# A change to a kernel

A Trainium2 kernel in raw Bass. Each change is traced through the code before it is run; then its result is given, and at the end why.

## The inputs

From the reference program:

~~~python
kernel_name = 'mk_conv_preact_d2_conv_nchw128_r4_6f4025'
_drawn_inputs = setup_inputs
def setup_inputs(seed: int=0):
    np.random.seed(seed)
    _w = jnp.asarray
    def _rec_inputs():
        import jax
        import jax.numpy as jnp
        _gk = jax.random.key(seed)
        x = -7.109e-05 + 0.9999 * jax.random.normal(jax.random.fold_in(_gk, 1), (8, 32, 64, 64), jnp.float32)
        return x
    x = _rec_inputs()
    def _L0_conv_setup():
        import jax, jax.numpy as jnp
        import numpy as np
        B, CIN, COUT, NH, M1, M2, H, W = (8, 32, 32, 1, 32, 32, 64, 64)
        HC = COUT // NH
        key = jax.random.key(seed)
        k1, k2, k3 = jax.random.split(key, 3)
        x = jax.random.normal(k1, (B, CIN, H, W), jnp.float32)
        scales = jnp.asarray(0.01 * 2.0 ** np.arange(NH), jnp.float32)
        weight = jax.random.normal(k2, (NH, HC, HC, M1, M2), jnp.float32) * scales[:, None, None, None, None]
        fc_w = jax.random.normal(k3, (COUT, CIN), jnp.float32) * np.float32(np.sqrt(2.0 / (CIN + COUT)))
        fc_b = jnp.zeros((COUT,), jnp.float32)
        return {'x': x, 'weight': weight, 'fc_w': fc_w, 'fc_b': fc_b}
    _L0_conv_all = _L0_conv_setup()
    _L0_conv_in = {k: v for k, v in _L0_conv_all.items() if k in ('weight', 'fc_w', 'fc_b')}
    del _L0_conv_all
    def _L1_conv_setup():
        import jax, jax.numpy as jnp
        from jax import lax
        import numpy as np
        B, CIN, COUT, H, W = (16, 32, 32, 32, 32)
        K_NUM, KH, KW = (16, 3, 3)
        key = jax.random.key(seed)
        k1, k2, k3 = jax.random.split(key, 3)
        x = jax.random.normal(k1, (B, CIN, H, W), dtype=jnp.float32)
        dft_weight = jax.random.normal(k2, (K_NUM, COUT, CIN, KH, KW, 2), dtype=jnp.float32) * 0.1
        ksm_w = jax.random.normal(k3, (K_NUM, CIN), dtype=jnp.float32) * 0.05
        bias = jnp.zeros((COUT,), dtype=jnp.float32)
        fbm_scale = jnp.ones((1, COUT, 1, 1), dtype=jnp.float32)
        return {'x': x, 'dft_weight': dft_weight, 'ksm_w': ksm_w, 'bias': bias, 'fbm_scale': fbm_scale}
    _L1_conv_all = _L1_conv_setup()
    _L1_conv_in = {k: v for k, v in _L1_conv_all.items() if k in ('dft_weight', 'ksm_w', 'bias', 'fbm_scale')}
    del _L1_conv_all
    return {'x': x, 'L0_conv_weight': _L0_conv_in['weight'], 'L0_conv_fc_w': _L0_conv_in['fc_w'], 'L0_conv_fc_b': _L0_conv_in['fc_b'], 'L1_conv_dft_weight': _L1_conv_in['dft_weight'], 'L1_conv_ksm_w': _L1_conv_in['ksm_w'], 'L1_conv_bias': _L1_conv_in['bias'], 'L1_conv_fbm_scale': _L1_conv_in['fbm_scale']}
def setup_inputs(seed=0):
    import zlib
    import numpy as np
    out = dict(_drawn_inputs(seed))
    spreads = {'L0_conv_fc_b': (0.0, 0.1), 'L1_conv_bias': (0.0, 0.1), 'L1_conv_fbm_scale': (1.0, 0.2)}
    factors = {}
    for name, (base, spread) in spreads.items():
        noise = np.random.default_rng([zlib.crc32(name.encode()), seed]).standard_normal(out[name].shape)
        drawn = base * np.exp(spread * noise) if base else spread * noise
        out[name] = jnp.asarray(drawn.astype(out[name].dtype))
    for name, factor in factors.items():
        out[name] = (out[name] * factor).astype(out[name].dtype)
    return out
~~~

## The kernel

This version passes the check below. Parts that the changes do not touch are left out, as marked.

~~~python
from contextlib import ExitStack
import numpy as np
import concourse.bass as bass
from concourse import mybir
F32 = mybir.dt.float32
ALU = mybir.AluOpType
ACT = mybir.ActivationFunctionType
AX_X = mybir.AxisListType.X
B, C, H, W = 8, 32, 64, 64
M1 = 32
NPIX = H * W
EPS = 1e-5
K_NUM = 16
CLIP = 10.0
SLOTS = 3
# ... lines 16 to 28 stand in the diff
NPARAM = P_SCALE_ROW + 32
def constants():
    th = 2 * np.pi / H
    m = np.arange(M1)
    h = np.arange(H)
    out = np.zeros((128, NCONST), np.float64)
    def put(name, a):
        k = 128 * CONSTS.index(name)
        out[:, k:k + 128] = a.reshape(128, 128)
    a = np.zeros((2, H, 2, 2, 8, 4))
    for p in range(2):
        for mg in range(4):
            t = th * np.outer(h, 8 * mg + np.arange(8))
            a[p, :, 0, p, :, mg] = np.cos(t)
            a[p, :, 1, p, :, mg] = -np.sin(t)
    put("fwd_h", a)
    t = th * np.outer(h, m)
    a = np.zeros((2, W, 2, 2, M1))
    a[0, :, 0, 0], a[0, :, 0, 1] = np.cos(t), -np.sin(t)
    a[1, :, 0, 0], a[1, :, 0, 1] = np.sin(t), np.cos(t)
    put("fwd_w", a)
    for name, (fr, fi) in (("inv_re", (np.cos, lambda t: -np.sin(t))), ("inv_im", (np.sin, np.cos))):
        a = np.zeros((2, 8, 4, 2, 2, H))
        for x in range(2):
            for ml in range(8):
                for mg in range(4):
                    t = th * (8 * mg + ml) * h
                    a[x, ml, mg, 0, x] = fr(t)
                    a[x, ml, mg, 1, x] = fi(t)
        put(name, a)
    a = np.zeros((2, 2, M1, 2, W))
    weight = np.where(m == 0, 1.0, 2.0)[:, None] / NPIX
    for y in range(2):
        a[0, y, :, y] = weight * np.cos(th * np.outer(m, h))
        a[1, y, :, y] = -weight * np.sin(th * np.outer(m, h))
    put("inv_w", a)
    put("mean_c", np.tile(np.eye(32), (4, 4)) / NPIX)
    put("eye", np.tile(np.eye(32), (4, 4)))
    a = np.zeros((128, 4, 32))
    for k in range(K_NUM):
        a[k, k % 4] = 1
        out[k, MASKK + k // 4] = 1
# ... lines 71 to 79 stand in the diff
    with ExitStack() as ctx:
        def sb(name, n):
            return ctx.enter_context(nc.sbuf_tensor(name, [128, n], F32))
        def sem(name):
            return ctx.enter_context(nc.semaphore(name))
        cst = sb("cst", NCONST)
        prm = sb("prm", NPARAM)
        x_buf = sb("x_buf", 4 * C * W)
        t_buf = sb("t_buf", 8192)
        y_buf = sb("y_buf", B * UB * WP)
        w_buf = sb("w_buf", B * (UB + 1) * WP)
        bd_buf = sb("bd_buf", 4096)
        q_buf = sb("q_buf", 4096)
        sq_trash, att_diag = q_buf[:, 0:2048], q_buf[:, 2048:2560]
        r_buf = sb("r_buf", 4096)
        taps = sb("taps", 4 * TAP_N)
# ... lines 96 to 103 stand in the diff
        def const(name):
# ... lines 105 to 124 stand in the diff
            return xh[:, k // 2, 8 * (k % 2):8 * (k % 2) + 8]
        def x_squares(k):
            at = 1024 * (k % 2)
            return q_buf[:, at:at + 1024].rearrange("p (c q w) -> p c q w", q=2, w=W)
        mixed = q_buf[:].rearrange("p (nl b ml g) -> p nl b ml g", nl=8, b=B, ml=8)
        r_modes = r_buf[:].rearrange("p (g o y n) -> p g o y n", g=2, y=2, o=32)
# ... lines 131 to 137 stand in the diff
        g2 = {k: st2[:, 48 + 8 * i:56 + 8 * i].rearrange("p (g b) -> p g b", g=2) for i, k in enumerate(names)}
        rd1, rsum = st2[:, 136:137], st2[:, 137:138]
        soft = sb("soft", 2 * 32)
        scale_row = prm[:, P_SCALE_ROW:P_SCALE_ROW + 32]
        scale_in = sb("scale_in", 32)
        slot = [ctx.enter_context(nc.psum_tensor(f"slot{i}", [128, 1024], F32)) for i in range(SLOTS)]
        small = ctx.enter_context(nc.psum_tensor("small", [128, 512], F32))
# ... lines 145 to 151 stand in the diff
        xb_in = [sem(f"xb_in{b}") for b in range(B)]
        stored = [sem(f"stored{k}") for k in range(2)]
        f1_done = sem("f1_done"); stat_done = sem("stat_done"); f2_done = sem("f2_done")
        mix_done = sem("mix_done"); fc_done = sem("fc_done"); i1_done = sem("i1_done")
        i2_done = sem("i2_done"); sum_done = sem("sum_done"); logits_done = sem("logits_done")
        spread_done = sem("spread_done"); agg_done = sem("agg_done")
        conv_done = sem("conv_done"); bias_done = sem("bias_done")
        sq_ready = sem("sq_ready"); y_act = sem("y_act"); std_ready = sem("std_ready")
        mixed_ready = sem("mixed_ready"); r_act = sem("r_act"); t_act = sem("t_act")
        sq2_ready = sem("sq2_ready"); std2_ready = sem("std2_ready"); exp_ready = sem("exp_ready")
        w1_ready = sem("w1_ready"); out_act = sem("out_act")
        y_dve = sem("y_dve"); sq_used = sem("sq_used"); mixed_dve = sem("mixed_dve")
        var_ready = sem("var_ready"); bd_ready = sem("bd_ready"); fcd_ready = sem("fcd_ready")
        r_dve = sem("r_dve"); t_dve = sem("t_dve"); xa_ready = sem("xa_ready"); out_dve = sem("out_dve")
        kern_ready = sem("kern_ready")
        var2_ready = sem("var2_ready"); pool_ready = sem("pool_ready"); mdiag_ready = sem("mdiag_ready")
        sigmoid_ready = sem("sigmoid_ready"); num_ready = sem("num_ready"); ksum_ready = sem("ksum_ready")
# ... lines 169 to 175 stand in the diff
        users += [("fc", k) for k in range(4)]
        users += [("i1", k) for k in range(5)] + [("i2", k) for k in range(4)]
        users += [("i1", k) for k in range(5, 8)] + [("i2", k) for k in range(4, 8)]
        users += [("conv", b) for b in range(B)]
        slot_of = {}
        for u in users:
            slot_of[u] = len(slot_of) % SLOTS
        slot_of.update({("f1", k): 2 for k in range(8)})
        slot_of.update({("f2", k): k for k in range(3)})
        slot_of.update({("mix", k): k % 3 for k in range(4)})
        first = users.index(("fc", 0))
# ... lines 187 to 193 stand in the diff
                 "conv": lambda k: [(out_act, k + 1), (out_dve, k + 1)]}
        def take_slot(pe, user):
            before = [u for u in users[:users.index(user)] if slot_of[u] == slot_of[user]]
            if before:
                stage, k = before[-1]
                for s, v in freed[stage](k):
                    pe.wait_ge(s, v)
            return slot[slot_of[user]]
        def f2_bank(k, xx):
            if k == 3:
                return (aggp, small)[xx][:]
            return slot[slot_of["f2", k]][:, 512 * xx:512 * xx + 512]
        def mixed_part(ml, xx):
            ps = slot[slot_of["mix", ml]][:, 512 * xx:512 * xx + 512]
            return mixed[:, :, :, 4 * xx + ml, :], ps.rearrange("p (nl b g) -> p nl b g", nl=8, b=B)
        def turned(k, half, g):
            dst = r_modes[:, g].rearrange("p o y (nq nl) -> p y nq o nl", nq=4)[:, :, :, :, 2 * k + half]
            c0 = 512 * half + 256 * g
            return dst, slot[slot_of["fc", k]][:, c0:c0 + 256].rearrange("p (y q o) -> p y q o", y=2, q=4)
        def columns(k, side):
# ... lines 214 to 227 stand in the diff
            sp.dma_start(cst[:, 0:128], consts[:, 0:128]).then_inc(fwd_h_in, 16)
            for k in range(8):
# ... lines 230 to 247 stand in the diff
            for n, b in enumerate((0, 2, 1, 3, 4, 6, 5, 7)):
                sp.wait_ge(xa_ready, 4 * (n // 2 + 1))
                sp.dma_start(xb[0:64, b, 1:UB + 1, 1:W + 1], xa[64:128, b, :, 1:W + 1]).then_inc(xb_in[b], 16)
                sp.dma_start(xb[64:128, b, 0:UB, 1:W + 1], xa[0:64, b, :, 1:W + 1]).then_inc(xb_in[b], 16)
            for b in range(B):
                sp.wait_ge(out_act, b + 1)
                parts = 2 if b == B - 1 else 1
                for n in range(parts):
                    if n == parts - 1:
                        sp.wait_ge(out_dve, b + 1)
                    us = slice(UB // parts * n, UB // parts * (n + 1))
                    for j in range(4):
                        sp.dma_start(out[b].rearrange("c (u j) w -> j c u w", j=4)[j, :, us],
                                     ost[32 * j:32 * j + 32, b % 2].rearrange("c (u w) -> c u w", w=W)[:, us]
                                     ).then_inc(stored[b % 2], 16)
            sp.wait_ge(stored[0], 16 * 4 * (B // 2))
# ... lines 264 to 278 stand in the diff
                nonlocal steps
                steps += 1
                ins.then_inc(pool, 1)
                gp.wait_ge(pool, steps)
            def tt(o, p, q, op):
                step(nc.gpsimd.tensor_tensor(o, p, q, op))
            def scaled(o, p, f):
                step(nc.gpsimd.tensor_scalar(o, p, f, None, ALU.mult))
            def n3(t):
                return dft_t[:, t, :].rearrange("p (u k) -> p u k", u=3)
            for z in range(2):
                tt(n3(z), a[:, z, 1], a[:, z, 2], ALU.add)
                tt(n3(2 + z), a[:, z, 1], a[:, z, 2], ALU.subtract)
            for z in range(2):
                tt(dft_v[:, z, :, 0], a[:, z, 0], n3(z), ALU.add)
# ... lines 294 to 296 left out
            for z in range(2):
                tt(n3(z), n3(z), a[:, z, 0], ALU.add)
            assert steps == DFT_READ
            for z, first, second in ((0, ALU.subtract, ALU.add), (1, ALU.add, ALU.subtract)):
                tt(dft_v[:, z, :, 1], n3(z), n3(3 - z), first)
                tt(dft_v[:, z, :, 2], n3(z), n3(3 - z), second)
            re, im = dft_v[:, 0], dft_v[:, 1]
            def row(kh):
                return tap[:, :, 3 * kh:3 * kh + 3, :].rearrange("p k t i -> p t k i")
            def by_kernel(t):
                return t.rearrange("p v (k i) -> p v k i", k=4)
            tt(n3(0), re[:, 1], re[:, 2], ALU.add)
            tt(n3(1), im[:, 1], im[:, 2], ALU.subtract)
            tt(row(0), by_kernel(re[:, 0]), by_kernel(n3(0)), ALU.add)
            scaled(n3(2), n3(0), -0.5)
            scaled(n3(1), n3(1), SIN60)
            tt(n3(3), n3(2), re[:, 0], ALU.add)
            tt(row(1), by_kernel(n3(3)), by_kernel(n3(1)), ALU.subtract)
            tt(row(2), by_kernel(n3(3)), by_kernel(n3(1)), ALU.add)
            nc.gpsimd.memset(tap_n[:, :, 288:289], 3.0).then_inc(taps_ready, 1)
        @block.scalar
        def _(act):
# ... lines 319 to 352 stand in the diff
                    act.activation(*turned(k, 0, g), ACT.Copy).then_inc(r_act, 1)
            def copy_t(k):
# ... lines 355 to 362 stand in the diff
                act.wait_ge(xa_ready, 2 * k + 2)
                for y in range(2):
                    if n >= 1:
                        act.wait_ge(sq2_ready, 2 * n - 1 + y)
                    act.activation(sq_trash[:, 512 * y:512 * y + 512].rearrange("p (u w) -> p u w", u=8),
                                   xa[:, 4 * g + 2 * y + x, 8 * half:8 * half + 8, 1:W + 1], ACT.Square,
                                   accum_out=part[:, g, 1, 2 * y + x, half:half + 1]).then_inc(sq2_ready, 1)
# ... lines 370 to 372 left out
            def softmax(g):
                z = soft[0:K_NUM, 32 * g:32 * g + 32]
                act.wait_ge(logits_done, g + 1)
                act.activation(z[:, 0:4], small[0:K_NUM, 64:68], ACT.Exp, scale=-1.0 / NPIX).then_inc(exp_ready, 1)
                act.wait_ge(sigmoid_ready, g + 1)
                act.activation(z[:, 12:16], z[:, 8:12], ACT.Exp).then_inc(exp_ready, 1)
            def weights(g):
                act.wait_ge(kern_ready, g + 1)
                kt = kern[:, 576:864]
                for i in range(4):
                    for kh in range(3):
                        j = kh + 1
                        act.activation(conv_w[1][32 * j:32 * j + 32, 96 * (4 * g + i):96 * (4 * g + i) + 96],
                                       kt[32 * i:32 * i + 32, 96 * kh:96 * kh + 96], ACT.Copy).then_inc(w1_ready, 1)
# ... lines 387 to 412 left out
            for b in range(2, B):
                out_copy(b)
        @block.vector
        def _(v):
            done = 0
            def chain(ins):
                nonlocal done
                done += 1
                ins.then_inc(dve, 1)
                v.wait_ge(dve, done)
# ... lines 423 to 453 stand in the diff
                k, xx = divmod(n, 2)
                z = f2_bank(k, xx).rearrange("p (b r n) -> p n b r", r=2, b=B)
                rstd = rstd1.unsqueeze(1).unsqueeze(3).broadcast_to([128, M1, B, 2])
                v.wait_ge(f2_done, n + 1)
                if n >= 2:
# ... lines 459 to 466 stand in the diff
                                                         op0=ALU.mult, op1=ALU.mult))
# ... lines 468 to 482 stand in the diff
                                    mask4.unsqueeze(2).broadcast_to([128, 4, 32]),
# ... lines 484 to 491 stand in the diff
                    nc.vector.tensor_copy(*turned(k, 1, g)).then_inc(r_dve, 1)
            def copy_t(k):
# ... lines 494 to 501 stand in the diff
                v.wait_ge(i2_done, k + 1)
                ps = slot[slot_of["i2", k]][:].rearrange("p (u y w) -> p u y w", u=8, y=2)
                for y in range(2):
                    b = 4 * g + 2 * y + x
                    us = slice(8 * half, 8 * half + 8)
                    nc.vector.scalar_tensor_tensor(
                        out=xa[:, b, us, 1:W + 1], in0=ps[:, :, y, :], scalar=mean1[:, b:b + 1],
                        in1=xr[:, b, us, :], op0=ALU.subtract, op1=ALU.add,
                        accum_out=part[:, g, 0, 2 * y + x, half:half + 1]).then_inc(xa_ready, 1)
            def bcast(ap, *shape):
                whole = list(ap.shape) + list(shape)
                for _ in shape:
                    ap = ap.unsqueeze(len(ap.shape))
                return ap.broadcast_to(whole)
            def row_sums(g):
                v.wait_ge(xa_ready, 8 * (g + 1))
                chain(nc.vector.tensor_reduce(g2["rowsum"][:, g], part[:, g, 0], AX_X, ALU.add))
            def variance(g):
                mean, msq = avg[:, g, 0], avg[:, g, 1]
                v.wait_ge(sum_done, g + 1)
                chain(nc.vector.tensor_reduce(avg[:, g], small[:, 32:48].rearrange("p (s b h) -> p s b h", s=2, b=4),
                                              AX_X, ALU.add))
                chain(nc.vector.tensor_tensor(g2["t"][:, g], mean, mean, ALU.mult))
                nc.vector.scalar_tensor_tensor(out=g2["var"][:, g], in0=msq, scalar=EPS, in1=g2["t"][:, g],
                                               op0=ALU.add, op1=ALU.subtract).then_inc(var2_ready, 1)
            def pooled(g):
# ... lines 528 to 531 left out
                nc.vector.tensor_tensor(g2["pool"][:, g], g2["centred"][:, g], g2["rstd"][:, g], ALU.mult).then_inc(pool_ready, 1)
            def scales(g):
                nc.vector.tensor_tensor(g2["mdiag"][:, g], avg[:, g, 0], mask4, ALU.mult).then_inc(mdiag_ready, 1)
                chain(nc.vector.tensor_tensor(g2["rdiag"][:, g], g2["rstd"][:, g], mask4, ALU.mult))
                chain(nc.vector.tensor_reduce(rd1, g2["rdiag"][:, g], AX_X, ALU.add))
                chain(nc.vector.scalar_tensor_tensor(out=g2["const"][:, g], in0=mean1[:, 4 * g:4 * g + 4],
                                                     scalar=bconst[:, 0:1], in1=avg[:, g, 0], op0=ALU.add, op1=ALU.add))
# ... lines 539 to 544 left out
            def by_group(g):
                z = soft[0:K_NUM, 32 * g:32 * g + 32]
                v.wait_ge(exp_ready, 2 * g + 2)
                nc.vector.tensor_tensor(z[:, 16:32].rearrange("p (k b) -> p k b", k=4),
                                        z[:, 12:16].unsqueeze(1).broadcast_to([K_NUM, 4, 4]),
                                        cst[0:K_NUM, MASKK:MASKK + 4].unsqueeze(2).broadcast_to([K_NUM, 4, 4]),
                                        ALU.mult).then_inc(num_ready, 1)
            def attention(g):
                v.wait_ge(spread_done, g + 1)
                nc.vector.tensor_tensor(
                    att_diag.rearrange("p (k b o) -> p k b o", b=4, k=4),
                    small[:, 128:144].rearrange("p (k b) -> p k b", k=4).unsqueeze(3).broadcast_to([128, 4, 4, 32]),
                    eye32.unsqueeze(1).unsqueeze(1).broadcast_to([128, 4, 4, 32]), ALU.mult).then_inc(att_ready, 1)
            def kernels(g):
# ... lines 559 to 569 left out
                nc.vector.tensor_tensor(kt[:, 128:160], kt[:, 128:160], eye32, ALU.add).then_inc(kern_ready, 1)
                v.wait_ge(kern_ready, g + 1)
                for i in range(4):
                    for kh in range(3):
                        at = 96 * (4 * g + i)
                        nc.vector.tensor_copy(conv_w[0][32 * kh:32 * kh + 32, at:at + 96],
                                              kt[32 * i:32 * i + 32, 96 * kh:96 * kh + 96]).then_inc(w0_ready, 1)
                nc.vector.tensor_reduce(ks, kt.rearrange("p (t o) -> p o t", t=9), AX_X, ALU.add).then_inc(ksum_ready, 1)
# ... lines 578 to 584 left out
            def bias_total(g):
                v.wait_ge(bias_done, g + 1)
                nc.vector.tensor_tensor(g2["btot"][:, g], g2["const"][:, g], small[:, 160:164],
                                        ALU.subtract).then_inc(bias_ready, 1)
            def out_copy(b):
# ... lines 590 to 594 left out
                nc.vector.tensor_scalar(ost[:, b % 2, 512:1024], slot[slot_of["conv", b]][:, 512:1024],
                                        g2["btot"][:, b // 4, b % 4:b % 4 + 1], None, ALU.add).then_inc(out_dve, 1)
# ... lines 597 to 631 left out
            out_copy(2)
            bias_total(1)
            for b in range(3, B):
                out_copy(b)
        @block.tensor
# ... lines 637 to 663 stand in the diff
                for b in (2 * s, 2 * s + 1):
                    col = 64 * b
                    for h in range(2):
                        f = 4 * ml + 2 * h
                        last = pe.matmul(ps[64 * h:64 * h + 64, col:col + 64],
                                         y_rows[:, b, f:f + 2, :].rearrange("w g c -> w (g c)"), const("fwd_w")[:, 0:64],
                                         start=True, stop=True)
# ... lines 671 to 689 stand in the diff
                pe.wait_ge(bd_act, 2 * (ml + 1))
                pe.wait_ge(modes_in[ml], 16)
                for xx in range(2):
                    for nl in range(8):
                        col = 512 * xx + 64 * nl
# ... lines 695 to 701 stand in the diff
                for half in range(2):
                    for bb in range(4):
                        last = pe.matmul(ps[:, 512 * half + 128 * bb:512 * half + 128 * bb + 128],
                                         mixed[:, 2 * k + half, 2 * bb:2 * bb + 2].rearrange("p b m g -> p (b m g)"),
                                         fc_diag[:], start=True, stop=True)
                    last.then_inc(fc_done, 1)
            def i1(k):
                ps = take_slot(pe, ("i1", k))
                g, c0 = k // 4, 8 * (k % 4)
                for i in range(8):
                    for ri, matrix in ((0, "inv_re"), (1, "inv_im")):
                        last = pe.matmul(ps[64 * ri:64 * ri + 64, 128 * i:128 * i + 128],
                                         r_modes[:, g, c0 + i].rearrange("p y n -> p (y n)"), const(matrix),
                                         start=True, stop=True)
                    if k == 7 and i == 3:
                        last.then_inc(i1_done, 1)
                last.then_inc(i1_done, 1)
            def i2(k, bank):
                ps = take_slot(pe, ("i2", k)) if bank == 0 else slot[slot_of["i2", k]]
                g, x, u0 = k // 4, (k // 2) % 2, 8 * (k % 2)
                for u in range(4 * bank, 4 * bank + 4):
                    h = 4 * (u0 + u)
                    last = pe.matmul(ps[:, 128 * u:128 * u + 128],
                                     t_rows[:, g, x, h:h + 4, :].rearrange("p j c -> p (j c)"), const("inv_w"),
                                     start=True, stop=True)
                if bank == 1:
                    last.then_inc(i2_done, 1)
# ... lines 729 to 739 left out
            def spread(g):
# ... lines 741 to 743 left out
            def aggregate(g):
                pe.wait_ge(att_ready, g + 1)
                if g == 0:
                    pe.wait_ge(taps_ready, 1)
                for kg in range(4):
                    last = pe.matmul(aggp[:, 0:TAP_N], att_diag[:, 128 * kg:128 * kg + 128], tap_n[:, kg],
                                     start=(kg == 0), stop=(kg == 3))
                last.then_inc(agg_done, 1)
            def mean_through_kernels(g):
                pe.wait_ge(ksum_ready, g + 1)
                pe.wait_ge(mdiag_ready, g + 1)
                for j in range(4):
                    last = pe.matmul(small[32 * j:32 * j + 32, 160:164], kern[:, 864:896], g2["mdiag"][:, g],
                                     start=True, stop=True)
                last.then_inc(bias_done, 1)
            def conv(b, half):
                if half == 0:
                    g = b // 4
                    if b % 4 == 0:
                        pe.wait_ge(w_zero, 2)
# ... lines 764 to 768 left out
                ps = slot[slot_of["conv", b]]
                u0 = 8 * half
                for kw in range(3):
                    for j, (r, src, u) in enumerate(((1, xb, u0), (0, xa, u0), (1, xa, u0), (0, xb, u0 + 1))):
                        last = pe.matmul(ps[32 * j:32 * j + 32, 512 * half:512 * half + 512], cw[r][:, b, kw, :],
                                         src[:, b, u:u + 8, kw:kw + W], start=(kw == 0), stop=(kw == 2))
                last.then_inc(conv_done, 1)
            pe.wait_ge(fwd_h_in, 16)
# ... lines 777 to 793 stand in the diff
                mix(ml)
# ... lines 795 to 802 stand in the diff
            for k in range(4):
                i1(k)
            pe.wait_ge(r_act, 8)
            pe.wait_ge(r_dve, 8)
# ... lines 807 to 846 left out
def kernel(**inputs):
# ... lines 848 to 855 left out
    arrays = {"x": array("x"), "w_modes": np.ascontiguousarray(modes), "dft_w": array("L1_conv_dft_weight"),
              "params": np.tile(params, (4, 1)), "consts": constants()}
# ... lines 858 to 863 left out
~~~

## The check

Each version is built for the chip and then run in the instruction-level simulator with its race detector on. The run must end, and the outputs must be finite and agree with the reference within bounds. A version can fail by a data race, a semaphore race, a deadlock, NaN or inf, wrong values, a read of memory that it has not written, or a refusal by the build. The simulator fills memory that was never written with NaN and refuses most reads of bytes that still belong to an earlier tile. The race detector takes semaphore waits and drains, with what follows from them, as order. Queue order serves between TensorE's matmuls and transposes, except in the row-tile case below; on another engine it does not order a compute instruction's write after an earlier compute instruction's read, whatever the distance. It also counts as data races, when nothing orders them, two engines on one PSUM bank and 32-partition quadrant, reads included; two matmuls from different row tiles of one tiling mode into one bank and quadrant; and two Pool instructions in which different Q7 cores both read or both write the same 16 partitions, the cores being counted from each operand's start partition. A wait on an engine's compute instruction covers its earlier compute instructions. Most reads of SBUF or PSUM bytes last written under another tensor's name are refused, padding included.

## Change 1, to the kernel above

~~~diff
--- before.py
+++ after.py
@@ -16,13 +16,12 @@
 WP = W + 2
 UB = 16
 SIN60 = float(np.sqrt(3.0) / 2)
-CONSTS = ["fwd_h", "fwd_w", "inv_re", "inv_im", "inv_w", "mean_c", "eye", "spread"]
+CONSTS = ["fwd_h", "fwd_w", "pick", "inv_re", "inv_im", "inv_w", "mean_c", "eye", "spread"]
+EPS1 = 128 * CONSTS.index("pick") + 96
+LATE = 128 * CONSTS.index("inv_re")
 MASK4 = 128 * len(CONSTS)
-HALF2 = MASK4 + 4
-MASKK = HALF2 + 2
-ONE = MASKK + 4
-EPS1 = ONE + 1
-NCONST = EPS1 + 1
+MASKK = MASK4 + 4
+NCONST = MASKK + 4
 TAP_N = 9 * 32 + 1
 DFT_READ = 12
 P_FC, P_KSM, P_FCB, P_BIAS, P_SCALE, P_SCALE_ROW = 0, 32, 48, 49, 50, 51
@@ -71,9 +70,10 @@
     put("spread", a)
     for j in range(4):
         out[32 * j:32 * j + 32, MASK4 + j] = 1
-    for p in range(2):
-        out[64 * p:64 * p + 64, HALF2 + p] = 1
-    out[:, ONE] = 1
+    a = np.zeros((4, 32, 128))
+    for c in range(32):
+        a[:, c, [c, 32 + c, 64 + 2 * (c // 2), 65 + 2 * (c // 2)]] = 1 / NPIX
+    put("pick", a)
     out[:, EPS1] = EPS
     return out.astype(np.float32)
 def spectral_then_attention_conv(nc, x, w_modes, dft_w, params, consts, out):
@@ -96,8 +96,8 @@
         conv_w = [sb(f"conv_w{r}", B * 3 * 32) for r in range(2)]
         fc_diag = sb("fc_diag", 128)
         row_sq = sb("row_sq", 8 * 16)[:].rearrange("p (s c q) -> p s c q", s=4, q=2)
-        stat1 = sb("stat1", 8 * 6)
-        sq_wide = sb("sq_wide", B * 32)[:].rearrange("p (b c x) -> p b c x", b=B, c=16)
+        stat1 = sb("stat1", 8 * 7)
+        ones_re, ones_par, picked = sb("ones_re", 128), sb("ones_par", 128), sb("picked", 96)
         bconst = sb("bconst", 2)
         kern = sb("kern", 3 * 288 + 32)
         st2 = sb("st2", 160)
@@ -105,20 +105,19 @@
             k = 128 * CONSTS.index(name)
             return cst[:, k:k + 128]
         mask4 = cst[:, MASK4:MASK4 + 4]
-        ones2 = cst[:, HALF2:HALF2 + 2]
-        one = cst[:, ONE:ONE + 1]
         eye32 = const("eye")[:, 0:32]
         xh = x_buf[:].rearrange("p (s c q w) -> p s c q w", s=4, c=16, q=2)
         xr = x_buf[:].rearrange("p (b u w) -> p b u w", b=B, u=UB)
         t_rows = t_buf[:].rearrange("p (g x h c) -> p g x h c", g=2, x=2, c=C)
         dft_sb = t_buf[:, 0:2304]
-        dft_v = t_buf[:, 4096:6400].rearrange("p (r u v k) -> p r u v k", r=2, u=3, v=3)
-        dft_t = t_buf[:, 6400:6400 + 4 * 384].rearrange("p (t n) -> p t n", t=4)
+        dft_v = bd_buf[:, 0:2304].rearrange("p (r u v k) -> p r u v k", r=2, u=3, v=3)
+        dft_t = bd_buf[:, 2304:2304 + 4 * 384].rearrange("p (t n) -> p t n", t=4)
         y_rows = y_buf[:, 0:8192].rearrange("p (b f c) -> p b f c", b=B, c=C)
         xa = y_buf[:].rearrange("p (b u w) -> p b u w", b=B, u=UB)
         xb = w_buf[:].rearrange("p (b u w) -> p b u w", b=B, u=UB + 1)
         modes = w_buf[:, 0:8192].rearrange("p (ml n xo) -> p ml n xo", xo=64, ml=4)
-        bd = [t[:].rearrange("p (g x n b r) -> p g x n b r", n=M1, x=2, b=B, g=4) for t in (bd_buf, r_buf)]
+        bd = [t.rearrange("p (g x n b r) -> p g x n b r", n=M1, x=2, b=B, g=4)
+              for t in (bd_buf[:], r_buf[:], x_buf[:, 0:4096], x_buf[:, 4096:8192])]
         zn = [t_buf[:, at:at + 512].rearrange("p (n b r) -> p n b r", n=M1, b=B) for at in (2304, 2816)]
         ost = bd_buf[:, 0:2048].rearrange("p (s n) -> p s n", s=2)
         def x_part(k):
@@ -131,7 +130,7 @@
         tap_n = taps[:].rearrange("p (k n) -> p k n", k=4)
         tap = tap_n[:, :, 0:288].rearrange("p k (t i) -> p k t i", t=9)
         cw = [t[:].rearrange("p (b k o) -> p b k o", b=B, k=3) for t in conv_w]
-        mean1, var1, std1, rstd1, dc1, tmp1 = (stat1[:, 8 * k:8 * k + 8] for k in range(6))
+        mean1, var1, std1, rstd1, dc1, tmp1, msq1 = (stat1[:, 8 * k:8 * k + 8] for k in range(7))
         part = st2[:, 0:32].rearrange("p (g s b h) -> p g s b h", g=2, s=2, b=4)
         avg = st2[:, 32:48].rearrange("p (g s b) -> p g s b", g=2, s=2)
         names = ["rowsum", "var", "std", "rstd", "pool", "mdiag", "rdiag", "btot", "t", "centred", "const"]
@@ -145,7 +144,7 @@
         aggp = ctx.enter_context(nc.psum_tensor("aggp", [128, 512], F32))
         fwd_h_in = sem("fwd_h_in"); cst_in = sem("cst_in"); prm_in = sem("prm_in")
         fwd_w_in = sem("fwd_w_in")
-        xh_in = [sem(f"xh_in{k}") for k in range(8)]
+        xh_in = [sem(f"xh_in{k}") for k in range(16)]
         modes_in = [sem(f"modes_in{k}") for k in range(4)]
         xr_in = [sem(f"xr_in{k}") for k in range(4)]
         dft_in = sem("dft_in")
@@ -169,7 +168,7 @@
         bias_ready = sem("bias_ready")
         att_ready = sem("att_ready"); w0_ready = sem("w0_ready"); pads_ready = sem("pads_ready")
         dve = sem("dve_done")
-        wide_ready = sem("wide_ready"); zn_ready = sem("zn_ready"); bd_act = sem("bd_act")
+        ones_ready = sem("ones_ready"); zn_ready = sem("zn_ready"); bd_act = sem("bd_act")
         bd_zero = sem("bd_zero"); w_zero = sem("w_zero"); pool = sem("pool_done"); taps_ready = sem("taps_ready")
         users = [("f2", 0), ("f2", 1)] + [("f1", k) for k in range(8)] + [("f2", 2)]
         users += [("mix", k) for k in range(4)]
@@ -187,7 +186,7 @@
         slot_of.update({u: (slot_of["f2", 2] + n) % SLOTS for n, u in enumerate(users[first:])})
         freed = {"f1": lambda k: [(y_act, k + 1), (y_dve, k + 1)],
                  "f2": lambda k: [(bd_ready, 2 * (k + 1))],
-                 "mix": lambda k: [(mixed_ready, k + 1), (mixed_dve, k + 1)],
+                 "mix": lambda k: [(mixed_dve, 2 * k + 2)] if k < 3 else [(mixed_ready, 1), (mixed_dve, 7)],
                  "fc": lambda k: [(r_act, 2 * (k + 1)), (r_dve, 2 * (k + 1))],
                  "i1": lambda k: [(t_act, k + 1), (t_dve, k + 1)],
                  "i2": lambda k: [(xa_ready, 2 * (k + 1))],
@@ -214,14 +213,14 @@
             g, c0 = k // 4, 8 * (k % 4)
             return (t_rows[:, g, :, :, c0 + 4 * side:c0 + 4 * side + 4],
                     slot[slot_of["i1", k]][:, 512 * side:512 * side + 512].rearrange("p (c x h) -> p x h c", c=4, x=2))
-        def y_part(k, half):
-            s, c0 = k // 2, 16 * (k % 2) + 8 * half
-            return (y_rows[:, 2 * s:2 * s + 2, :, c0:c0 + 8],
-                    slot[slot_of["f1", k]][:, 512 * half:512 * half + 512].rearrange("p (q c f) -> p q f c", q=2, c=8))
+        def y_part(k, q):
+            s, c0 = k // 2, 16 * (k % 2)
+            return (y_rows[:, 2 * s + q, :, c0:c0 + 16],
+                    slot[slot_of["f1", k]][:, 512 * q:512 * q + 512].rearrange("p (c f) -> p f c", c=16))
         def load_rows(eng, k, q):
             b, c0 = 2 * (k // 2) + q, 16 * (k % 2)
             eng.dma_start(x_part(k)[:, :, q, :], x[b, c0:c0 + 16].rearrange("(c x) h w -> (x h) c w", x=2)
-                          ).then_inc(xh_in[k], 16)
+                          ).then_inc(xh_in[2 * k + q], 16)
         block = ctx.enter_context(nc.Block())
         @block.sync
         def _(sp):
@@ -230,18 +229,19 @@
                 for q in range(2):
                     load_rows(sp, k, q)
                 if k == 1:
-                    sp.dma_start(cst[:, 128:192], consts[:, 128:192]).then_inc(fwd_w_in, 16)
-                    sp.dma_start(cst[:, 256:NCONST], consts[:, 256:NCONST]).then_inc(cst_in, 16)
+                    sp.dma_start(cst[:, 128:EPS1 + 1], consts[:, 128:EPS1 + 1]).then_inc(fwd_w_in, 16)
             for ml in range(4):
                 sp.dma_start(modes[:, ml].rearrange("p n xo -> p (n xo)"), w_modes[:, ml]).then_inc(modes_in[ml], 16)
-                if ml == 0:
-                    sp.dma_start(dft_sb.rearrange("p (k n) -> p k n", k=4),
-                                 dft_w.rearrange("(kg kl) o i kh kw z -> (kl o) kg (i kh kw z)", kg=4)).then_inc(dft_in, 16)
+                if ml == 1:
+                    sp.dma_start(cst[:, LATE:NCONST], consts[:, LATE:NCONST]).then_inc(cst_in, 16)
+            sp.dma_start(dft_sb.rearrange("p (k n) -> p k n", k=4),
+                         dft_w.rearrange("(kg kl) o i kh kw z -> (kl o) kg (i kh kw z)", kg=4)).then_inc(dft_in, 16)
             sp.dma_start(prm[:], params).then_inc(prm_in, 16)
             sp.wait_ge(f1_done, 16)
-            sp.wait_ge(sq_ready, 8)
-            sp.wait_ge(mix_done, 6)
+            sp.wait_ge(sq_ready, 9)
             for b in (0, 2, 1, 3, 4, 6, 5, 7):
+                if b in (0, 4):
+                    sp.wait_ge(mix_done, 6 if b == 0 else 8)
                 for j in range(4):
                     sp.dma_start(xr[32 * j:32 * j + 32, b],
                                  x[b].rearrange("c (u j) w -> j c u w", j=4)[j]).then_inc(xr_in[2 * (b // 4) + b % 2], 16)
@@ -264,15 +264,27 @@
             sp.wait_ge(stored[1], 16 * 4 * (B // 2 + 1))
         @block.gpsimd
         def _(gp):
+            for n, (ap, value) in enumerate(((ones_re[:], 0.0), (ones_re[0:64], 1.0), (ones_par[:], 0.0),
+                                             (ones_par[0:64, 0:128:2], 1.0), (ones_par[64:128, 1:128:2], 1.0))):
+                nc.gpsimd.memset(ap, value).then_inc(ones_ready, 1)
+                gp.wait_ge(ones_ready, n + 1)
             nc.gpsimd.memset(bd_buf[:], 0.0).then_inc(bd_zero, 1)
+            gp.wait_ge(bd_zero, 1)
             nc.gpsimd.memset(r_buf[:], 0.0).then_inc(bd_zero, 1)
-            nc.gpsimd.wait_ge(bd_zero, 2)
+            gp.wait_ge(bd_zero, 2)
             nc.gpsimd.memset(conv_w[0][96:128, :], 0.0).then_inc(w_zero, 1)
             gp.wait_ge(w_zero, 1)
             nc.gpsimd.memset(conv_w[1][0:32, :], 0.0).then_inc(w_zero, 1)
+            gp.wait_ge(w_zero, 2)
+            gp.wait_ge(f1_done, 16)
+            gp.wait_ge(sq_ready, 9)
+            gp.wait_ge(bd_ready, 1)
+            nc.gpsimd.memset(x_buf[:, 0:4096], 0.0).then_inc(bd_zero, 1)
+            gp.wait_ge(bd_zero, 3)
+            nc.gpsimd.memset(x_buf[:, 4096:8192], 0.0).then_inc(bd_zero, 1)
+            gp.wait_ge(bd_zero, 4)
             gp.wait_ge(dft_in, 16)
-            gp.wait_ge(bd_ready, 1)
-            gp.wait_ge(w_zero, 2)
+            gp.wait_ge(mix_done, 2)
             a = dft_sb.rearrange("p (k u v z) -> p z v u k", u=3, v=3, z=2)
             steps = 0
             def step(ins):
@@ -319,34 +331,37 @@
             def copy_y(k):
                 act.wait_ge(f1_done, 2 * k + 1)
                 act.activation(*y_part(k, 0), ACT.Copy).then_inc(y_act, 1)
-            for k in range(8):
-                act.wait_ge(xh_in[k], 32)
+            def square_x(k, *qs):
+                sq, src = x_squares(k), x_part(k)
+                for q in qs:
+                    act.wait_ge(xh_in[2 * k + q], 16)
+                if len(qs) == 1:
+                    sq, src = sq[:, :, qs[0]], src[:, :, qs[0]]
                 if k >= 2:
                     act.wait_ge(sq_used, k - 1)
-                act.activation(x_squares(k), x_part(k), ACT.Square).then_inc(sq_ready, 1)
+                act.activation(sq, src, ACT.Square).then_inc(sq_ready, 1)
+            for k in range(7):
+                square_x(k, 0, 1)
                 copy_y(k)
+            square_x(7, 0)
+            square_x(7, 1)
+            copy_y(7)
             act.wait_ge(var_ready, 1)
             act.activation(std1, var1, ACT.Sqrt, bias=cst[:, EPS1:EPS1 + 1]).then_inc(std_ready, 1)
             def blocks(n):
                 k, xx = divmod(n, 2)
                 act.wait_ge(zn_ready, n + 1)
                 if k >= 2:
-                    act.wait_ge(mix_done, 2 * (k - 1))
+                    act.wait_ge(bd_zero, k + 1)
                 for g in range(1, 4):
                     ps = slice(32 * g, 32 * g + 32)
-                    ins = act.activation(bd[k % 2][ps, g, xx], zn[n % 2][ps], ACT.Copy)
+                    ins = act.activation(bd[k][ps, g, xx], zn[n % 2][ps], ACT.Copy)
                 ins.then_inc(bd_act, 1)
-            def copy_mixed(ml):
-                act.wait_ge(mix_done, 2 * ml + 1)
-                act.activation(*mixed_part(ml, 0), ACT.Copy).then_inc(mixed_ready, 1)
             act.wait_ge(bd_zero, 2)
-            for n in range(6):
+            for n in range(8):
                 blocks(n)
-            copy_mixed(0)
-            blocks(6)
-            blocks(7)
-            for ml in range(1, 4):
-                copy_mixed(ml)
+            act.wait_ge(mix_done, 7)
+            act.activation(*mixed_part(3, 0), ACT.Copy).then_inc(mixed_ready, 1)
             for k in range(4):
                 act.wait_ge(fc_done, 2 * k + 1)
                 for g in range(2):
@@ -355,8 +370,6 @@
                 act.wait_ge(i1_done, k + 1)
                 if k == 0:
                     act.wait_ge(pool, DFT_READ)
-                if k == 4:
-                    act.wait_ge(taps_ready, 1)
                 act.activation(*columns(k, 0), ACT.Copy).then_inc(t_act, 1)
             def squares(k, n):
                 g, x, half = k // 4, (k // 2) % 2, k % 2
@@ -423,31 +436,32 @@
             def copy_y(k):
                 v.wait_ge(f1_done, 2 * k + 2)
                 nc.vector.tensor_copy(*y_part(k, 1)).then_inc(y_dve, 1)
-            def sum_squares(k):
-                v.wait_ge(sq_ready, k + 1)
-                nc.vector.tensor_reduce(row_sq[:, k // 2, 8 * (k % 2):8 * (k % 2) + 8], x_squares(k), AX_X,
-                                        ALU.add).then_inc(sq_used, 1)
-            def widen(s):
-                v.wait_ge(sq_used, 2 * s + 2)
-                nc.vector.tensor_tensor(
-                    sq_wide[:, 2 * s:2 * s + 2],
-                    row_sq[:, s].rearrange("p c q -> p q c").unsqueeze(3).broadcast_to([128, 2, 16, 2]),
-                    ones2.unsqueeze(1).unsqueeze(1).broadcast_to([128, 2, 16, 2]), ALU.mult).then_inc(wide_ready, 1)
+            def sum_squares(k, q=None):
+                sq, dst = x_squares(k), row_sq[:, k // 2, 8 * (k % 2):8 * (k % 2) + 8]
+                if q is not None:
+                    sq, dst = sq[:, :, q], dst[:, :, q]
+                v.wait_ge(sq_ready, k + 1 + (q or 0))
+                nc.vector.tensor_reduce(dst, sq, AX_X, ALU.add).then_inc(sq_used, 1)
+            def pick(s):
+                v.wait_ge(stat_done, s + 1)
+                chain(nc.vector.tensor_tensor(picked[:], small[:, 96 * s:96 * s + 96], const("pick")[:, 0:96], ALU.mult))
+                nc.vector.tensor_reduce(msq1[:, 2 * s:2 * s + 2], picked[:, 64:96].rearrange("p (c q) -> p q c", q=2),
+                                        AX_X, ALU.add)
+                chain(nc.vector.tensor_reduce(mean1[:, 2 * s:2 * s + 2], picked[:, 0:64].rearrange("p (b c) -> p b c", b=2),
+                                              AX_X, ALU.add))
             for k in range(7):
                 sum_squares(k)
                 copy_y(k)
-                if k == 1:
-                    v.wait_ge(cst_in, 16)
-                if k % 2:
-                    widen(k // 2)
-            sum_squares(7)
+                if k == 2:
+                    v.wait_ge(fwd_w_in, 16)
+                if k in (3, 5, 6):
+                    pick(k // 2 - 1 if k < 6 else 2)
+            sum_squares(7, 0)
+            sum_squares(7, 1)
             copy_y(7)
-            widen(3)
-            v.wait_ge(stat_done, 1)
-            chain(nc.vector.tensor_scalar(mean1, small[:, 0:8], 1.0 / NPIX, None, ALU.mult))
+            pick(3)
             chain(nc.vector.tensor_tensor(tmp1, mean1, mean1, ALU.mult))
-            nc.vector.scalar_tensor_tensor(out=var1, in0=small[:, 8:16], scalar=1.0 / NPIX, in1=tmp1, op0=ALU.mult,
-                                           op1=ALU.subtract).then_inc(var_ready, 1)
+            nc.vector.tensor_tensor(var1, msq1, tmp1, ALU.subtract).then_inc(var_ready, 1)
             v.wait_ge(std_ready, 1)
             chain(nc.vector.reciprocal(rstd1, std1))
             def operand(n):
@@ -459,8 +473,8 @@
                     v.wait_ge(bd_act, n - 1)
                 nc.vector.tensor_tensor(zn[n % 2], z, rstd, ALU.mult).then_inc(zn_ready, 1)
                 if k >= 2:
-                    v.wait_ge(mix_done, 2 * (k - 1))
-                ins = nc.vector.tensor_tensor(bd[k % 2][0:32, 0, xx], z[0:32], rstd[0:32], ALU.mult)
+                    v.wait_ge(bd_zero, k + 1)
+                ins = nc.vector.tensor_tensor(bd[k][0:32, 0, xx], z[0:32], rstd[0:32], ALU.mult)
                 if n == 0:
                     chain(ins)
                     chain(nc.vector.scalar_tensor_tensor(out=dc1, in0=mean1, scalar=float(NPIX), in1=rstd1,
@@ -468,15 +482,10 @@
                     dc = bd[0][0:32, 0, 0, 0, :, 0]
                     ins = nc.vector.tensor_tensor(dc, dc, dc1[0:32], ALU.subtract)
                 ins.then_inc(bd_ready, 1)
-            def copy_mixed(ml):
-                v.wait_ge(mix_done, 2 * ml + 2)
-                nc.vector.tensor_copy(*mixed_part(ml, 1)).then_inc(mixed_dve, 1)
             v.wait_ge(bd_zero, 2)
-            for n in range(6):
+            for n in range(8):
                 operand(n)
-            copy_mixed(0)
-            operand(6)
-            operand(7)
+            v.wait_ge(cst_in, 16)
             v.wait_ge(prm_in, 16)
             nc.vector.tensor_tensor(fc_diag[:].rearrange("p (q o) -> p q o", q=4),
                                     prm[:, P_FC:P_FC + 32].unsqueeze(1).broadcast_to([128, 4, 32]),
@@ -484,8 +493,11 @@
                                     ALU.mult).then_inc(fcd_ready, 1)
             chain(nc.vector.tensor_tensor(bconst[:, 0:1], prm[:, P_BIAS:P_BIAS + 1], prm[:, P_SCALE:P_SCALE + 1], ALU.mult))
             chain(nc.vector.tensor_tensor(bconst[:, 0:1], bconst[:, 0:1], prm[:, P_FCB:P_FCB + 1], ALU.add))
-            for ml in range(1, 4):
-                copy_mixed(ml)
+            for ml in range(4):
+                for xx in range(2):
+                    if (ml, xx) != (3, 0):
+                        v.wait_ge(mix_done, 2 * ml + xx + 1)
+                        nc.vector.tensor_copy(*mixed_part(ml, xx)).then_inc(mixed_dve, 1)
             for k in range(4):
                 v.wait_ge(fc_done, 2 * k + 2)
                 for g in range(2):
@@ -494,8 +506,6 @@
                 v.wait_ge(i1_done, k + 1 if k < 7 else 9)
                 if k == 0:
                     v.wait_ge(pool, DFT_READ)
-                if k == 4:
-                    v.wait_ge(taps_ready, 1)
                 nc.vector.tensor_copy(*columns(k, 1)).then_inc(t_dve, 1)
             def add_x(k):
                 g, x, half = k // 4, (k // 2) % 2, k % 2
@@ -637,27 +647,23 @@
         def _(pe):
             def f1(k):
                 ps = slot[slot_of["f1", k]]
-                pe.wait_ge(xh_in[k], 32)
-                for half in range(2):
+                for q in range(2):
+                    pe.wait_ge(xh_in[2 * k + q], 16)
                     if k:
-                        pe.wait_ge((y_act, y_dve)[half], k)
-                    for q in range(2):
-                        for i in range(4):
-                            col = 512 * half + 256 * q + 64 * i
-                            for ri in range(2):
-                                last = pe.matmul(ps[64 * ri:64 * ri + 64, col:col + 64], x_part(k)[:, 4 * half + i, q, :],
-                                                 const("fwd_h")[:, 64 * ri:64 * ri + 64], start=True, stop=True)
+                        pe.wait_ge((y_act, y_dve)[q], k)
+                    for i in range(8):
+                        col = 512 * q + 64 * i
+                        for ri in range(2):
+                            last = pe.matmul(ps[64 * ri:64 * ri + 64, col:col + 64], x_part(k)[:, i, q, :],
+                                             const("fwd_h")[:, 64 * ri:64 * ri + 64], start=True, stop=True)
                     last.then_inc(f1_done, 1)
-            def first_sums(s):
-                pe.wait_ge(wide_ready, s + 1)
-                for b in (2 * s, 2 * s + 1):
-                    for g in range(4):
-                        pe.matmul(small[32 * g:32 * g + 32, b:b + 1], y_rows[:, b, 0, :], ones2[:, 0:1], start=True, stop=True)
-                    for g in range(4):
-                        last = pe.matmul(small[32 * g:32 * g + 32, 8 + b:9 + b], sq_wide[:, b].rearrange("p c x -> p (c x)"),
-                                         one, start=True, stop=True)
-                if s == 3:
-                    last.then_inc(stat_done, 1)
+            def sums(s):
+                pe.wait_ge(y_act, 2 * s + 2)
+                pe.wait_ge(y_dve, 2 * s + 2)
+                pe.matmul(small[:, 96 * s:96 * s + 64], ones_re[:], y_rows[:, 2 * s:2 * s + 2, 0, :], start=True, stop=True)
+                pe.wait_ge(sq_used, 2 * s + 2 if s < 3 else 9)
+                pe.matmul(small[:, 96 * s + 64:96 * s + 96], ones_par[:], row_sq[:, s].rearrange("p c q -> p (c q)"),
+                          start=True, stop=True).then_inc(stat_done, 1)
             def f2_part(k, xx, s):
                 ps = f2_bank(k, xx)
                 ml = 4 * xx + k
@@ -671,19 +677,16 @@
                 if s == 3:
                     last.then_inc(f2_done, 1)
             def f2(k):
-                if k < 3:
+                if k == 2:
                     take_slot(pe, ("f2", k))
                 for xx in range(2):
                     if (k, xx) == (3, 1):
                         pe.wait_ge(bd_ready, 1)
                     for s in range(4):
                         f2_part(k, xx, s)
-            def pair(s):
-                pe.wait_ge(y_act, 2 * s + 2)
-                pe.wait_ge(y_dve, 2 * s + 2)
-                f2_part(0, 0, s)
-                f2_part(0, 1, s)
-                first_sums(s)
+            def pair(k, s):
+                f2_part(k, 0, s)
+                f2_part(k, 1, s)
             def mix(ml):
                 ps = take_slot(pe, ("mix", ml))
                 pe.wait_ge(bd_ready, 2 * (ml + 1))
@@ -695,7 +698,7 @@
                         for nq in range(4):
                             n = 8 * nq + nl
                             last = pe.matmul(ps[32 * nq:32 * nq + 32, col:col + 64], modes[:, ml, n, 32 * xx:32 * xx + 32],
-                                             bd[ml % 2][:, :, xx, n].rearrange("p g b r -> p b g r"), start=True, stop=True)
+                                             bd[ml][:, :, xx, n].rearrange("p g b r -> p b g r"), start=True, stop=True)
                     last.then_inc(mix_done, 1)
             def fc(k):
                 ps = take_slot(pe, ("fc", k))
@@ -777,17 +780,23 @@
             for k in range(3):
                 f1(k)
             pe.wait_ge(fwd_w_in, 16)
-            pe.wait_ge(cst_in, 16)
-            pair(0)
+            pe.wait_ge(ones_ready, 5)
+            sums(0)
+            pair(0, 0)
             f1(3)
             f1(4)
-            pair(1)
+            sums(1)
+            pair(0, 1)
             f1(5)
             f1(6)
-            pair(2)
+            sums(2)
+            pair(0, 2)
             f1(7)
-            pair(3)
-            f2(1)
+            for s in range(3):
+                pair(1, s)
+            sums(3)
+            pair(0, 3)
+            pair(1, 3)
             f2(2)
             f2(3)
             for ml in range(4):
@@ -795,8 +804,9 @@
             pe.wait_ge(fcd_ready, 1)
             for k in range(4):
                 if k == 0:
-                    pe.wait_ge(mixed_ready, 4)
-                    pe.wait_ge(mixed_dve, 4)
+                    pe.wait_ge(mixed_ready, 1)
+                    pe.wait_ge(mixed_dve, 7)
+                    pe.wait_ge(cst_in, 16)
                 fc(k)
             pe.wait_ge(r_act, 7)
             pe.wait_ge(r_dve, 7)
~~~

### Trace

1. Hunks in order.
 - Constants: "pick" inserted at 256, EPS1=352, LATE=384, MASK4=1152, MASKK=1156, NCONST=1160; HALF2 and ONE removed.
 - `constants()`: pick matrix written.
 - Buffers: `ones_re`, `ones_par`, `picked`, `msq1` added, `sq_wide` gone; `dft_v`/`dft_t` move to bd_buf; `bd` has four operands, two in x_buf.
 - Semaphores: `xh_in` 16, `ones_ready`; `freed["mix"]` altered.
 - `y_part` is split by q; `load_rows` increments per q.
 - Sync: constants behind fwd_h loaded in two parts, xr loads wait on mix_done 6 and 8.
 - Pool: five ones memsets, two x_buf memsets, wait on mix_done 2.
 - Scalar: square 7 in halves, blocks 0..7, one mixed copy; taps wait removed.
 - Vector: `sum_squares` halves, `pick(s)` on bank `small`, operands 0..7, seven mixed copies; taps wait removed.
 - Tensor: f1 by q, `sums(s)` into `small`, f2(0) and f2(1) interleaved, mix on bd[ml], fc waits.

2. Constants. The load that raises fwd_w_in covers columns 128..352: fwd_w, pick 256..351 and EPS1=352. `put("pick", a)` comes before `out[:, EPS1] = EPS`, so the epsilon survives. The late load covers 384..1159. Columns 353..383 are never loaded and no printed line reads them (`const("pick")[:, 0:96]`). Vector waits fwd_w_in at k=2, before pick(0) at k=3. Scalar reads EPS1 after var_ready, which follows that wait.

3. Values of the sums. For f=0 the real rows are partitions 0..63, so `ones_re` gives the sum over w for 2×32 columns on all 128 rows. Row 32j+c picks columns c and 32+c, scaled by 1/NPIX, giving mean1. `ones_par` gives even rows x=0 and odd rows x=1; row m picks 64+2*(c//2)+q, where the channel is 2c'+x. The means of squares match the channel. Widths: 96*3+96=384 of 512 columns.

4. f1 and y_part. f1(k) q writes bank q of slot 2 in 8 blocks of 64 columns, each (x, f), so columns are channel*32+f. `"p (c f) -> p f c"` with c=16 gives [128,32,16], equal to the destination. Before overwriting, bank 0 waits y_act k and bank 1 y_dve k, the engines that read those banks. f1_done is 2k+1 after q=0, as `copy_y` expects. Closed.

5. Squares. sq_ready counts 1..7 for k=0..6, then 8 and 9. Vector waits k+1+q, so 8 and 9. `square_x(7, ..)` waits sq_used 6, the release of k=5's buffer half. `sums(3)` waits sq_used 9, both halves. Closed.

6. x_buf as operands. Pool waits f1_done 16 and sq_ready 9, the last readers of x, then zeroes 0..4095 (bd_zero 3) and 4096..8191 (bd_zero 4). operand and blocks with k=2 wait 3, with k=3 wait 4. xr[0..3] overlays bd[2] and waits mix_done 6; xr[4..7] overlays bd[3] and waits 8. Each closes.

7. DFT scratch in bd_buf. Pool waits mix_done 2, the last read of bd[0]. Could `ost` overwrite scratch in use? Convolution output follows agg_done, and `aggregate(0)` waits taps_ready, incremented after every Pool step. t_buf past 4096 no longer holds scratch, so the removed taps wait protects nothing; dft_sb at 0..2303 is still guarded by `wait_ge(pool, DFT_READ)`.

8. Pool memsets. Each of the five is followed by `gp.wait_ge(ones_ready, n + 1)`, so overlapping writes, including those starting at partition 64, are ordered. PE waits 5.

9. f2 order. s==3 increments come in order (0,0),(0,1),(1,0),(1,1), matching operand n's wait on n+1. pair(1, 0..2) reads y already waited for by sums(0..2). f2(0) and f2(1) have no earlier user in slots 0 and 1.

10. Bank `small`. Question: can sums(s+1) write it while pick(s) reads it? Vector's order at k=3 is sum_squares(3) (sq_used 4), copy_y(3) (y_dve 4), then pick(0), since `pick(k // 2 - 1 ...)` gives 0. pick(0) waits stat_done 1 and its `tensor_tensor` reads `small[:, 0:96]` on all partitions.

11. PE's order is sums(0), pair(0,0), f1(3), f1(4), sums(1). f1(4) waits y_act 4 and y_dve 4. sums(1) waits `2 * s + 2` = 4 on both, writes `small[:, 96:160]`, then waits sq_used 4 and writes 160..191. y_dve 4 comes from copy_y(3) and sq_used 4 from sum_squares(3), both ahead of pick(0)'s read. The `dve` chain count is not waited for by PE here. Nothing orders pick(0)'s read against sums(1)'s writes.

12. The columns are disjoint, 0..95 against 96..191, but `small` is one 2 KiB bank and both sides touch all four quadrants. The Trainium skill's PSUM page says a TensorE write and a VectorE read on one bank and quadrant collide even at different columns. The check counts this pair.

13. Middle and last trips. pick(1) at k=5 follows copy_y(5) (y_dve 6); sums(2) waits y_dve 6 and sq_used 6, the same gap. pick(2) at k=6 follows copy_y(6) (y_dve 7); sums(3) waits y_dve 8, from copy_y(7), issued later, so that one is covered. `f2_bank(3, 1)` is guarded by bd_ready 1, after pick(3).

14. Remaining: mixed copies. Mix 3 reuses slot 0 after mixed_dve 2, both of Vector's copies of mix 0. fc waits mixed_ready 1 and mixed_dve 7, so all eight parts are present. No cycle appears: pick(1) needs sums(1), which precedes f1(5) on PE, and pick(2) needs sums(2), which precedes f1(7).

15. Forecast: the arithmetic and the buffer moves hold, and no hang is seen. The unordered pair is sums(1) against pick(0), repeated for sums(2) against pick(1), on bank `small`. It exists whatever the timing, so a data race through a PSUM bank conflict is expected first.

Verdict before the run: it fails with a data race (chance of passing: 7 in 100).

### Result

The version failed with a data race.

~~~text
PsumBankConflict: PSUM bank conflict (core 0): PE WRITE(small) and the earlier DVE READ(small) both use PSUM bank 6, partitions 0-31, and nothing orders them: the earlier instruction is DVE instruction #9 and engine PE is only synchronized with DVE instructions through #8.
Prior Instruction I-509 : DVE TensorTensor wait:S[stat_done]>=1 out=[dt.float32@picked_set:[[96, 128], [1, 96]]] in=[dt.float32@small_set:[[512, 128], [1, 96]], dt.float32@cst_set+256:[[1160, 128], [1, 96]]] op=AluOpType.mult  update:S[dve_done]++1
Current Instruction I-1022 :  PE Matmult wait:S[y_dve]>=4 out=[dt.float32@small_set+96:[[512, 128], [1, 64]]] in=[dt.float32@y_buf_set+2048:[[8448, 128], [1024, 2], [1, 32]], dt.float32@ones_re_set:[[128, 128], [1, 128]]] start_tensor_calc=True stop_tensor_calc=True tile_size=(128, 128) tile_position=(0, 0) 
~~~

## Trying a fix

Step 11 found this. DVE instruction #9 is the `tensor_tensor` of `pick(0)`; `y_dve` 4 covers only #8, `copy_y(3)`. PE's `Matmult` is the first of `sums(1)`. Waiting for `dve` at `2 * s - 1` supplies each pick's read, also for step 13's `sums(2)`.

~~~diff
--- before.py
+++ after.py
@@ -659,4 +659,6 @@
                     last.then_inc(f1_done, 1)
             def sums(s):
+                if s:
+                    pe.wait_ge(dve, 2 * s - 1)
                 pe.wait_ge(y_act, 2 * s + 2)
                 pe.wait_ge(y_dve, 2 * s + 2)
~~~

Each `pick` makes two chained increments, its read of `small` being the first, so counts 1, 3 and 5 cover the three earlier picks. Chained increments are ordered after the counted one, so no semaphore race is expected. No cycle: `pick(s - 1)` needs only `sums(s - 1)` and f1 work that PE issued before `sums(s)`. The remaining risk is a second fault hidden later, in the x_buf operands or left-out lines. Chance of passing: 86 in 100.

The patched version passed the check.

The run confirms that both pairs, `sums(1)` and `sums(2)`, are now ordered, in the simulator; the patched version was not run on a chip. The patch cures the fault: TensorE gives up overlapping a pick's read. At s = 3 its wait repeats what y_dve 8 gave. The forecast's "needs only" is false: `pick(0)` also needs Scalar's squares and `v.wait_ge(fwd_w_in, 16)`. Issuing `pick(0)` and `pick(1)` ahead of their trips' `copy_y(k)` would also do.

## Why change 1 failed

The deciding rule, from the check and the Trainium skill's PSUM page, is that two engines on one bank and quadrant need ordering whatever the columns. Before the change, the sums were read only after all `first_sums`, behind `v.wait_ge(stat_done, 1)`, with stat_done raised only at s == 3. A chip can be harmed: the page measures wrong reads and a collision error when the accesses overlap. Whether they overlap here was not run.

The trace in hindsight. The forecast was right, and steps 10 to 12 decided it. Step 13's second pair, `sums(2)` against `pick(1)`, is not named by the message, but it follows from the same code, and the patched version orders it by the same wait. The pass of the patched version also supports, in the simulator, the moved DFT scratch, the x_buf operands and the pick arithmetic of steps 3, 6 and 7, which it keeps.

To carry over. When the reading of a PSUM bank after its last matmul is split into reads interleaved with later matmuls, check that each later matmul that touches a quadrant of that bank which a read also touches is ordered after that read, even if the columns are disjoint. A wait on a semaphore raised by the read itself, or by a later compute instruction of the reading engine, gives that order, whether the wait stands at the matmul, earlier in TensorE's queue, or reaches it through another engine's waits.
